# A change to a kernel

A Trainium2 kernel in raw Bass. Each change is traced through the code before it is run; then its result is given, and at the end why.

## The inputs

From the reference program:

~~~python
kernel_name = 'mk_perceiver_d1_seqx_r2_b5b8dc'
~~~

The reference program's inputs, by name, type and shape:

~~~text
x: float32 [2, 128, 2048]
ctx_4096: float32 [2, 2048, 2048]
L0_xattn_x1_scale: float32 [1]
L0_xattn_x1_zp: float32 [1]
L0_xattn_x2_scale: float32 [1]
L0_xattn_x2_zp: float32 [1]
L0_attn_Wq: float32 [2048, 2048]
L0_attn_Wkv: float32 [2048, 128]
L0_attn_Wo: float32 [2048, 2048]
L0_ffn_qweight: int32 [256, 2048]
L0_ffn_qzeros: int32 [16, 256]
L0_ffn_scales: float32 [16, 2048]
L0_ffn_bias: float32 [2048]
~~~

## The kernel

This version passes the check below. Parts that the changes do not touch are left out, as marked.

~~~python
import numpy as np
import concourse.bass as bass
from concourse import mybir
from contextlib import ExitStack
F32 = mybir.dt.float32
F32R = mybir.dt.float32r
BF16 = mybir.dt.bfloat16
U8 = mybir.dt.uint8
U16 = mybir.dt.uint16
I32 = mybir.dt.int32
ALU = mybir.AluOpType
ACT = mybir.ActivationFunctionType
AXX = mybir.AxisListType.X
P = 128
B = 2
D = 2048
KT = D // P
CH = 512
NCH = D // CH
HEADS = 32
DH = D // HEADS
GRP = 4
PAIRS = KT // GRP
UNITS = B * GRP
EPS = 1e-5
QSHIFT = 128.0
MASKED = -3.0e38
RING = 4
CTX_RING = 2 * RING
Q8 = 8
BITS = 4
GROUPSIZE = 128
QROWS = D * BITS // 32
HALVES = QROWS // P
PACK = 32 // BITS
PER_GROUP = GROUPSIZE // PACK
CTX_TILES = B * KT
GROUPS = D // GROUPSIZE
NPAIR = KT // 2
HALF = P // 2
CORR_AT = (0, 16, 33)
BIAS_AT = (32, 49)
W_Q, W_O, W_F, W_END = 0, 16, 32, 48
USED = list(range(W_O + 3)) + [W_O + 4, W_O + 3] + list(range(W_O + 5, W_END))
def slot_of(w):
    return w % RING if w < W_O else (w - W_O) % (RING + 1)
def before_in_slot(w):
    if w < W_O + RING:
        return w - RING
    return W_O - 1 if w == W_O + RING else w - RING - 1
def slopes():
    start = 2.0 ** (-2.0 ** (-(np.log2(HEADS) - 3)))
    return [float(np.float32(start ** (i + 1))) for i in range(HEADS)]
def perceiver(nc, x, ctx_in, s1, z1, s2, z2, wq, wkv, wo, qweight, qzeros, scales, bias, out):
    ctx_pairs = ctx_in.rearrange("b (t p e) n -> (b t) p e n", p=P, e=2)
    wq_rows = wq.rearrange("(p t) n -> p t n", t=KT)
    wkv_rows = wkv.rearrange("(p t) n -> p t n", t=KT)
    wo_rows = wo.rearrange("(t p) n -> p t n", p=P)
    with ExitStack() as ec:
        def sb(name, shape, dt):
            return ec.enter_context(nc.sbuf_tensor(name, shape, dt))
        def sem(name):
            return ec.enter_context(nc.semaphore(name))
        resid = sb("resid", [P, B, D], F32)
        work = sb("work", [P, B, D], F32)
        with nc.sbuf_tensor("nib_pad", [P, D], F32), nc.sbuf_tensor("nib_a", [P, D], F32) as nib_a, \
                nc.sbuf_tensor("raw_fifth", [P, D], F32) as raw_fifth, \
                nc.sbuf_tensor("corr_r", [P, D], F32R) as corr_r:
            pass
        with nc.sbuf_tensor("corr_pad", [P, 3, D], F32), nc.sbuf_tensor("corr_rows", [P, D], F32) as corr_rows:
            pass
        xt = sb("xt", [P, 2, KT, B * P], F32R)
        xt_hi, xt_lo = xt[:, 0], xt[:, 1]
        with nc.sbuf_tensor("ctx_more", [P, RING, D], F32) as ctx_more:
            pass
        w_hi = sb("w_hi", [P, RING, D], F32R)
        with nc.sbuf_tensor("raw", [P, RING, D], F32) as raw:
            pass
        w_lo = sb("w_lo", [P, RING, D], F32R)
        scale = sb("scale", [P, HALVES, D], F32)
        with nc.sbuf_tensor("a16", [P, B, D], BF16) as a16, nc.sbuf_tensor("a8", [P, B, D], U8) as a8:
            pass
        with nc.sbuf_tensor("kv_pad", [P, D], F32), nc.sbuf_tensor("kv_raw", [P, D], F32) as kv_raw, \
                nc.sbuf_tensor("at", [P, KT, B * P], BF16) as at, nc.sbuf_tensor("q16", [P, 2, D], BF16) as q16:
            pass
        hd = sb("hd", [P, 2, KT, B * P], F32R)
        hd_hi, hd_lo = hd[:, 0], hd[:, 1]
        with nc.sbuf_tensor("q8", [P, Q8, D], U8) as q8:
            pass
        with nc.sbuf_tensor("packed", [P, HALVES, D], I32) as packed:
            pass
        qt = sb("qt", [P, B, CH], F32)
        prob_t = sb("prob_t", [P, 2, 2 * CH], F32)
        k_rep = sb("k_rep", [P, B, 2, P], F32)
        v_rep = sb("v_rep", [P, B, 4, DH], F32)
        with nc.sbuf_tensor("sel", [P, NCH, P], F32R) as sel, nc.sbuf_tensor("colsum_hi", [P, CH], F32R) as colsum_hi, \
                nc.sbuf_tensor("colsum", [P, CH], F32R) as colsum:
            pass
        scale_hi = sb("scale_hi", [P, HALVES, D], BF16)
        kv_t = sb("kv_t", [P, B * P], F32)
        sums_hi = sb("sums_hi", [P, B * P], F32)
        v_rows = sb("v_rows", [P, B, DH], F32)
        slope = sb("slope", [P, GRP, 2], F32)
        kv_scale = sb("kv_scale", [P, 1], F32)
        ident = sb("ident", [P, P], F32)
        ident16 = sb("ident16", [P, P], BF16)
        ones16 = sb("ones16", [P, P], BF16)
        group_sum = sb("group_sum", [P, B, P], F32)
        rsum = sb("rsum", [P, B * P], F32R)
        prm_row = sb("prm_row", [1, 4], F32)
# ... lines 111 to 126 left out
        neg_mx = sb("neg_mx", [P, 2, 8], F32)
        den = sb("den", [P, 2, 8], F32)
        rden = sb("rden", [P, 2, 8], F32)
        part_lo = sb("part_lo", [P, 2], F32)
        part_sum = sb("part_sum", [P, 2, B], F32)
        row_no = sb("row_no", [P, 1], I32)
        lower_row = sb("lower_row", [P, 1], F32)
        sel_at = sb("sel_at", [P, 2, NCH], F32)
        sel_col = sb("sel_col", [P, NCH], F32)
        dif_hi = sb("dif_hi", [P, 1], F32R)
        dif_lo = sb("dif_lo", [P, 1], F32)
        kq = work[:, 0, 0:CH]
        kq_mask = work[:, 0, CH:2 * CH]
        prob_slots = [work[:, 1, 0:D // 2], work[:, 1, D // 2:D], work[:, 0, D // 2:D]]
        corr = corr_rows[:]
        corr_z = nib_a[:]
        corr_up = work[:, 0].bitcast(F32R)
        nib_slots = [nib_a[:], packed[:, 1], work[:, 0]] + [(nib_a[:], work[:, 1], work[:, 0])[m % 3]
                                                           for m in range(3, NPAIR)]
        zraw = kv_t[:].bitcast(I32)
        rsum_t = sums_hi[:]
        kv_hi_t = hd_hi.rearrange("p k m -> p (k m)")[:, 0:D]
        kv_lo_t = hd_hi.rearrange("p k m -> p (k m)")[:, D:2 * D]
        hi_slots = [w_hi[:, s] for s in range(RING)] + [xt_hi.rearrange("p k m -> p (k m)")[:, 0:D]]
        lo_slots = [w_lo[:, s] for s in range(RING)] + [xt_lo.rearrange("p k m -> p (k m)")[:, 0:D]]
        raw_slots = [raw[:, s] for s in range(RING)] + [raw_fifth[:]]
        ctx_slots = [raw[:, s] for s in range(RING)] + [ctx_more[:, s] for s in range(RING)]
        ctx_pair_slots = [t[:, s:s + 2] for t in (raw, ctx_more) for s in (0, 2)]
        bank = ec.enter_context(nc.psum_tensor("bank", [P, 8, CH], F32))
        x_loaded = [sem(f"x_loaded{b}") for b in range(B)]
        prm_loaded = sem("prm_loaded")
        prm_spread = sem("prm_spread")
        wkv_loaded = sem("wkv_loaded")
        ctx_loaded = [sem(f"ctx_loaded{s}") for s in range(CTX_RING // 2)]
        ALONE = 4
        ctx_last = [sem(f"ctx_last{e}") for e in range(ALONE)]
        w_loaded = [sem(f"w_loaded{s}") for s in range(RING + 1)]
        packed_loaded = [sem(f"packed_loaded{h}") for h in range(HALVES)]
        scales_loaded = [sem(f"scales_loaded{h}") for h in range(HALVES)]
        corr_loaded = sem("corr_loaded")
        bias_loaded = sem("bias_loaded")
        k_dup = sem("k_dup")
        v_dup = sem("v_dup")
        v_dup_act = sem("v_dup_act")
        v_out = sem("v_out")
        stored = sem("stored")
        idents_set = sem("idents_set")
        eps_set = sem("eps_set")
        pool_step = sem("pool_step")
        kq_set = sem("kq_set")
        dve_step = sem("dve_step")
        prm_set = sem("prm_set")
        var_set = sem("var_set")
        sd_set = sem("sd_set")
        a16_set = sem("a16_set")
        norm1 = sem("norm1")
        a8_set = sem("a8_set")
        at_done = sem("at_done")
        at_set = sem("at_set")
        ctx_q = sem("ctx_q")
        ctx_c = sem("ctx_c")
        ctx_mm = sem("ctx_mm")
        sel_rows = sem("sel_rows")
        sel_set = sem("sel_set")
# ... lines 191 to 196 left out
        hi_out = sem("hi_out")
        lo_out = sem("lo_out")
        w_hi_set = sem("w_hi_set")
        w_lo_set = sem("w_lo_set")
# ... lines 201 to 239 left out
        COLSUM_BANK = (4, 3)
        CTX_ORDER = ((3, 0, 1, 2), (0, 1, 2, 3))
        AT_BANK = 6
        Q_BANK = ((0, 1), (2, 3), (0, 1), (2, 3))
        KV_BANK = 7
        BLOCK_BANK = 4
        BLK = 32
        O_BANK = ((0, 1), (2, 3), (0, 1), (6, 7))
        HEADS_AT = bank[:, BLOCK_BANK:BLOCK_BANK + 4, 0:B * P]
        def tr_bank(n, g):
            if n == 0:
                return g % 3
            return (1, 2, 3, 5)[g] if n == 1 else 4 * (n % B) + g
        def nibble_values(m, e):
            return nib_slots[m].bitcast(BF16).rearrange("p (n e) -> p n e", e=2)[:, :, e]
        def arrivals(w):
            return 16 * sum(slot_of(v) == slot_of(w) for v in range(w + 1))
        def sum_copies(b):
            at = HALF * b + CORR_AT[1]
            return group_sum[:, b, at:at + 2 * (GROUPS + 1)].rearrange("p (k c) -> p k c", k=2)[:, :, 0:GROUPS]
        def sums_twice(b):
            return group_sum[:, b, HALF * b:HALF * b + GROUPS].unsqueeze(1).to_broadcast([P, 2, GROUPS])
        def slot_free(engine, w):
            if w >= RING:
                engine.wait_ge(w_used, USED.index(before_in_slot(w)) + 1)
        def attention_over(engine):
            engine.wait_ge(lo_out, 4 * B + UNITS)
        @block.sync
        def _(sp):
# ... lines 269 to 280 left out
            def load_granule(rows, base, w):
                slot_free(sp, w)
                n, kq = divmod(w - base, 4)
                sp.dma_start(raw_slots[slot_of(w)].rearrange("p (t n) -> p t n", t=4),
                             rows[:, 4 * kq:4 * kq + 4, n * CH:(n + 1) * CH]).then_inc(w_loaded[slot_of(w)], 16)
            for w in range(W_Q, W_O):
                if w < RING:
                    sp.wait_ge(ctx_q, CTX_TILES - CTX_RING + w + 1)
                if w == RING:
                    sp.wait_ge(a16_set, 2)
                    sp.dma_start(kv_raw[:].rearrange("p (t n) -> p t n", t=KT), wkv_rows).then_inc(wkv_loaded, 16)
                load_granule(wq_rows, W_Q, w)
                if w in (9, 13):
# ... lines 294 to 307 left out
            for at in [HALF * b + s for b in range(B) for s in BIAS_AT]:
                sp.dma_start(corr[at:at + 1, :], bias.unsqueeze(0)).then_inc(bias_loaded, 16)
            for w in range(W_O + 12, W_O + 14):
                load_granule(wo_rows, W_O, w)
# ... lines 312 to 324 left out
        def _(pool):
            steps = [0]
            def link(ins):
                steps[0] += 1
                ins.then_inc(pool_step, 1)
                pool.wait_ge(pool_step, steps[0])
# ... lines 331 to 368 left out
            for r in range(1, 4):
                rows = slice(BLK * r, BLK * r + BLK)
                link(nc.gpsimd.tensor_scalar(kq[rows], kq[rows], 1.0, float(BLK * r), ALU.mult, ALU.add))
            link(nc.gpsimd.tensor_scalar(kq_mask, kq, 0.0, MASKED, ALU.is_gt, ALU.mult))
            nc.gpsimd.tensor_tensor(kq, kq, kq_mask, ALU.add).then_inc(kq_set, 1)
            pool.wait_ge(k_dup, 8)
            pool.wait_ge(w_used, USED.index(W_O - 1) + 1)
# ... lines 376 to 378 left out
        def _(act):
            def sqrt_of(n):
                b = n % B
                act.wait_ge(var_set, n + 1)
                nc.scalar.activation(sd2[:, b:b + 1], mv[:, b, 1:2], ACT.Sqrt, bias=eps_col[:],
                                     scale=0.25).then_inc(sd_set, 1)
            def round_ctx(i):
                if i < CTX_TILES - ALONE:
                    act.wait_ge(ctx_loaded[i // 2 % len(ctx_pair_slots)], 16 * (i // CTX_RING + 1))
                else:
                    act.wait_ge(ctx_last[i - CTX_TILES + ALONE], 16)
                if i >= Q8:
                    act.wait_ge(ctx_c, i - Q8 + 1)
                nc.scalar.activation(q8[:, i % Q8], ctx_slots[i % CTX_RING], ACT.Identity, bias=prm[:, 3:4],
                                     scale=inv[:, 2:3]).then_inc(ctx_q, 1)
            def quantise_rows(b):
                act.wait_ge(norm1, b + 1)
                nc.scalar.activation(a8[:, b], work[:, b, :], ACT.Identity, bias=prm[:, 1:2],
                                     scale=inv[:, 0:1]).then_inc(a8_set, 1)
            def upper(n, g):
                b = n % B
                to = xt_hi if n < B else hd_hi
                act.wait_ge(tr_done, 4 * n + g + 1)
                nc.scalar.activation(to[:, 4 * g:4 * g + 4, b * P:(b + 1) * P],
                                     bank[:, tr_bank(n, g), :].rearrange("p (t m) -> p t m", t=4),
                                     ACT.Copy).then_inc(hi_out, 1)
            def upper_w(i):
                w = USED[i]
                s = slot_of(w)
                act.wait_ge(w_loaded[s], arrivals(w))
                if w < RING:
                    act.wait_ge(ctx_q, CTX_TILES - RING + w + 1)
                nc.scalar.activation(hi_slots[s], raw_slots[s], ACT.Copy).then_inc(w_hi_set, 1)
            def upper_scales(h):
                act.wait_ge(scales_loaded[h], 16 * (GROUPS // HALVES))
                nc.scalar.activation(scale_hi[:, h], scale[:, h], ACT.Copy).then_inc(scale_hi_set, 1)
            def exps(u):
                act.wait_ge(mx_set, u + 1)
                prob = prob_slots[u % 3]
                for h in range(2 * PAIRS):
                    c = slice(h * P, (h + 1) * P)
                    ins = nc.scalar.activation(prob[:, c], prob[:, c], ACT.Exp, scale=-1.0,
                                               bias=neg_mx[:, u % 2, h:h + 1], accum_out=den[:, u % 2, h:h + 1])
                ins.then_inc(exp_done, 1)
            def heads_hi(g):
                act.wait_ge(av_done, g + 1)
                nc.scalar.activation(hd_hi[:, 4 * g:4 * g + 4, :], HEADS_AT, ACT.Copy).then_inc(hi_out, B)
            for i, p in enumerate((s1, z1, s2, z2)):
                act.dma_start(prm_row[0:1, i:i + 1], p.unsqueeze(0)).then_inc(prm_loaded, 16)
            act.wait_ge(eps_set, 1)
            nc.scalar.activation(warm[:], eps_col[:], ACT.Sqrt)
            sqrt_of(0)
            act.wait_ge(prm_set, 1)
            round_ctx(0)
            quantise_rows(0)
            for i in range(1, 11):
                round_ctx(i)
            sqrt_of(1)
            round_ctx(11)
            round_ctx(12)
            quantise_rows(1)
            for i in range(13, KT + 7):
                round_ctx(i)
            sqrt_of(2)
            for i in range(KT + 7, KT + 9):
                round_ctx(i)
            for g in range(2):
                upper(0, g)
            for i in range(KT + 9, CTX_TILES):
                round_ctx(i)
            for w in range(4):
                upper_w(w)
            sqrt_of(3)
            act.wait_ge(wkv_loaded, 16)
            act.wait_ge(at_done, B)
            nc.scalar.activation(kv_hi_t, kv_raw[:], ACT.Copy).then_inc(kv_hi_set, 1)
            for g in range(4):
                upper(1, g)
            upper_w(4)
            upper_w(5)
            act.wait_ge(kv_out, 1)
            for i in range(4):
                for c in range(2):
                    nc.scalar.activation(k_rep[BLK * i:BLK * i + BLK, :, c, :],
                                         kv_t[BLK * c:BLK * c + BLK, :].rearrange("p (b k) -> p b k", b=B),
                                         ACT.Copy).then_inc(k_dup, 1)
            upper_w(6)
            act.wait_ge(v_out, 1)
            for j in range(4):
                for i in range(2, 4):
                    nc.scalar.activation(v_rep[BLK * i:BLK * i + BLK, :, j, :], v_rows[BLK * j:BLK * j + BLK],
                                         ACT.Copy).then_inc(v_dup_act, 1)
            nc.scalar.activation(warm[:], eps_col[:], ACT.Exp)
            for n in range(1, NCH + 1):
                ua, ub = 2 * n - 2, 2 * n - 1
                upper_w(4 * n + 3)
                exps(ua)
                exps(ub)
                upper_w(4 * n + 4)
                upper_w(4 * n + 5)
                heads_hi(n - 1)
                if n < NCH:
                    upper_w(4 * n + 6)
# ... lines 482 to 484 left out
            def less_eight(m):
                act.wait_ge(nib_set, m + 1)
                values = nib_slots[m]
                nc.scalar.activation(values.bitcast(BF16), values.bitcast(U16), ACT.Copy,
                                     bias=-8.0).then_inc(d8_set, 1)
            for w in range(W_O + 6, W_O + 13):
                upper_w(w)
            act.wait_ge(bias_loaded, 16 * 4)
            attention_over(act)
            nc.scalar.activation(corr_up, corr, ACT.Copy).then_inc(corr_hi, 1)
            for w in range(W_O + 13, W_O + 16):
                upper_w(w)
            def group_sums(b, groups):
                for g in groups:
                    rows = work[:, b, g * GROUPSIZE:(g + 1) * GROUPSIZE]
                    ins = nc.scalar.activation(rows, rows, ACT.Copy, accum_out=group_sum[:, b, HALF * b + g:HALF * b + g + 1])
                if g == GROUPS - 1:
                    ins.then_inc(rs_sum, 1)
                    act.wait_ge(rs_sum, b + 1)
                    nc.scalar.activation(sum_copies(b), sums_twice(b), ACT.Copy).then_inc(rs_rows, 1)
            less_eight(0)
            less_eight(1)
            sqrt_of(4)
            for g in range(4):
                upper(2, g)
            act.wait_ge(masks_set, 1)
            group_sums(0, range(12))
            sqrt_of(5)
# ... lines 513 to 520 left out
        def _(dve):
            steps = [0]
            def link(ins):
                steps[0] += 1
                ins.then_inc(dve_step, 1)
                dve.wait_ge(dve_step, steps[0])
            def moments(b, ins):
                link(ins)
                nc.vector.bn_aggr(mv[:, b, :], stats[:, b].rearrange("p c s -> p (c s)")).then_inc(var_set, 1)
            def stats_of(b, n):
                return nc.vector.bn_stats(stats[:, b, n, :], resid[:, b, n * CH:(n + 1) * CH])
            def reciprocal_sd(n):
                b = n % B
                dve.wait_ge(var_set, n + 1)
                nc.vector.tensor_scalar(var4[:, b:b + 1], mv[:, b, 1:2], 0.25, EPS / 4, ALU.mult, ALU.add)
                dve.wait_ge(sd_set, n + 1)
                link(nc.vector.reciprocal(nt[:, 0:1], sd2[:, b:b + 1]))
                link(nc.vector.scalar_tensor_tensor(out=nt[:, 1:2], in0=nt[:, 0:1], scalar=var4[:, b:b + 1],
                                                    in1=sd2[:, b:b + 1], op0=ALU.mult, op1=ALU.add))
                link(nc.vector.reciprocal(rstd[:, b:b + 1], nt[:, 1:2]))
            def normalise(b):
                return nc.vector.tensor_scalar(work[:, b, :], resid[:, b, :], mv[:, b, 0:1], rstd[:, b:b + 1],
                                               ALU.subtract, ALU.mult)
            def normalise_half(b, h):
                work_at, resid_at = (rows[:, b, :].rearrange("m (p t) -> m p t", t=KT)[:, :, KT // 2 * h:KT // 2 * (h + 1)]
                                     for rows in (work, resid))
                return nc.vector.tensor_scalar(work_at, resid_at, mv[:, b, 0:1], rstd[:, b:b + 1],
                                               ALU.subtract, ALU.mult)
            def remainder(n, g):
                b = n % B
                hi, lo = (xt_hi, xt_lo) if n < B else (hd_hi, hd_lo)
                dve.wait_ge(hi_out, 4 * n + g + 1 + (0 if n < B else UNITS))
                nc.vector.tensor_tensor(lo[:, 4 * g:4 * g + 4, b * P:(b + 1) * P],
                                        bank[:, tr_bank(n, g), :].rearrange("p (t m) -> p t m", t=4),
                                        hi[:, 4 * g:4 * g + 4, b * P:(b + 1) * P].bitcast(F32),
                                        ALU.subtract).then_inc(lo_out, 1)
            def first_upper(g):
                dve.wait_ge(tr_done, g + 1)
                dve.wait_ge(hi_out, g)
                nc.vector.tensor_copy(xt_hi[:, 4 * g:4 * g + 4, 0:P],
                                      bank[:, tr_bank(0, g), :].rearrange("p (t m) -> p t m", t=4)).then_inc(hi_out, 1)
            def remainder_w(i):
                s = slot_of(USED[i])
                dve.wait_ge(w_hi_set, i + 1)
                nc.vector.tensor_tensor(lo_slots[s], raw_slots[s], hi_slots[s].bitcast(F32),
                                        ALU.subtract).then_inc(w_lo_set, 1)
            dve.wait_ge(prm_spread, 1)
            link(nc.vector.tensor_copy(prm[:], bank[:, 5, 0:4]))
            link(nc.vector.reciprocal(inv[:], prm[:]))
            link(nc.vector.tensor_scalar(dif[:], prm[:], -1.0, QSHIFT, ALU.mult, ALU.add))
            link(nc.vector.tensor_tensor(ss[:], prm[:, 0:1], prm[:, 2:3], ALU.mult))
            nc.vector.tensor_scalar(kdd[:], dif[:, 1:2], dif[:, 3:4], float(D), ALU.mult, ALU.mult).then_inc(prm_set, 1)
            def selector():
                dve.wait_ge(sel_rows, 2)
                link(nc.vector.tensor_scalar(row_no[:], row_no[:], 16, None, ALU.bitwise_and))
                nc.vector.tensor_scalar(lower_row[:], row_no[:], -1.0 / 16, None, ALU.mult)
                link(nc.vector.tensor_copy(dif_hi[:], dif[:, 1:2]))
                link(nc.vector.tensor_tensor(dif_lo[:], dif[:, 1:2], dif_hi[:].bitcast(F32), ALU.subtract))
                link(nc.vector.tensor_scalar(sel_col[:], sel_at[:, 1], dif_lo[:], None, ALU.mult))
                link(nc.vector.scalar_tensor_tensor(out=sel_col[:], in0=sel_at[:, 0], scalar=dif_hi[:].bitcast(F32),
                                                    in1=sel_col[:], op0=ALU.mult, op1=ALU.add))
                for n in range(NCH):
                    ins = nc.vector.tensor_scalar(sel[:, n, :], ones16[:], sel_col[:, n:n + 1], None, ALU.mult)
                ins.then_inc(sel_set, 1)
            def lower_rows():
                dve.wait_ge(idents_set, 4)
                dve.wait_ge(masks_set, 1)
                halves = ident[:].rearrange("p (b c) -> p b c", b=B)
                for x, (start, stop) in enumerate(((CORR_AT[1], CORR_AT[2]), (CORR_AT[2], BIAS_AT[1]))):
                    link(nc.vector.tensor_reduce(part_sum[:, x, :], halves[:, :, start:stop], AXX, ALU.add))
                    nc.vector.scalar_tensor_tensor(out=part_lo[:, x:x + 1], in0=part_sum[:, x, 0:1], scalar=-1.0,
                                                   in1=part_sum[:, x, 1:2], op0=ALU.mult,
                                                   op1=ALU.subtract).then_inc(part_set, 1)
            def first_moments(b):
                dve.wait_ge(x_loaded[b], 16)
                for n in range(NCH):
                    ins = stats_of(b, n)
                moments(b, ins)
            def normalise_first(b):
                reciprocal_sd(b)
                normalise(b).then_inc(norm1, 1)
            def shift_first(b):
                dve.wait_ge(a8_set, b + 1)
                nc.vector.tensor_scalar(a16[:, b, :], a8[:, b, :], -QSHIFT, None, ALU.add, ALU.add,
                                        accum_out=rowsum[:, b:b + 1]).then_inc(a16_set, 1)
                dve.wait_ge(a16_set, b + 1)
            def add_row_term(b):
                link(nc.vector.tensor_scalar(rowterm[:, b:b + 1], rowsum[:, b:b + 1], dif[:, 3:4], kdd[:],
                                             ALU.mult, ALU.add))
                link(nc.vector.tensor_scalar(rowterm[:, b:b + 1], rowterm[:, b:b + 1], ss[:], None, ALU.mult))
                link(nc.vector.tensor_scalar(resid[:, b, :], resid[:, b, :], rowterm[:, b:b + 1], None, ALU.add))
            def first_t_out(b):
                dve.wait_ge(at_done, b + 1)
                for h in range(2):
                    nc.vector.tensor_copy(at[:, 8 * h:8 * h + 8, b * P:(b + 1) * P],
                                          bank[:, AT_BANK + h, :].bitcast(BF16).rearrange("p (t m) -> p t m", t=8)
                                          ).then_inc(at_set, 1)
            def convert_ctx(i):
                dve.wait_ge(ctx_q, i + 1)
                if i >= 2:
                    dve.wait_ge(ctx_mm, i - 1)
                nc.vector.tensor_scalar(q16[:, i % 2], q8[:, i % Q8], -QSHIFT, None, ALU.add).then_inc(ctx_c, 1)
            def colsums(b):
                dve.wait_ge(ctx_mm, KT * (b + 1))
                link(nc.vector.tensor_copy(colsum_hi[:], bank[:, COLSUM_BANK[b], :]))
                nc.vector.scalar_tensor_tensor(out=colsum[:], in0=colsum_hi[:].bitcast(F32), scalar=lower_row[:],
                                               in1=bank[:, COLSUM_BANK[b], :], op0=ALU.mult,
                                               op1=ALU.add).then_inc(colsum_out, 1)
            def first_residual(b, n):
                c = slice(n * CH, (n + 1) * CH)
                dve.wait_ge(ctx_done, NCH * b + CTX_ORDER[b].index(n) + 1)
                nc.vector.scalar_tensor_tensor(out=resid[:, b, c], in0=bank[:, 4 * b + n, :], scalar=ss[:],
                                               in1=resid[:, b, c], op0=ALU.mult, op1=ALU.add).then_inc(resid1, 1)
            def first_stats(b, n):
                dve.wait_ge(resid1, NCH * b + CTX_ORDER[b].index(n) + 1)
                return stats_of(b, n)
            first_moments(0)
            normalise_first(0)
            selector()
            shift_first(0)
            convert_ctx(0)
            lower_rows()
            first_t_out(0)
            convert_ctx(1)
            convert_ctx(2)
            add_row_term(0)
            for i in range(3, 7):
                convert_ctx(i)
            first_moments(1)
# ... lines 650 to 677 left out
            for g in range(2, 4):
# ... lines 679 to 681 left out
                convert_ctx(KT + 5 + 2 * g)
            for i in range(KT + 12, CTX_TILES):
                convert_ctx(i)
            colsums(1)
# ... lines 686 to 696 left out
            dve.wait_ge(kv_hi_set, 1)
            nc.vector.tensor_tensor(kv_lo_t, kv_raw[:], kv_hi_t.bitcast(F32), ALU.subtract).then_inc(kv_lo_set, 1)
            remainder_w(4)
            remainder_w(5)
            def q_blocks(u):
                n, b = divmod(u, B)
                if b == 0:
                    dve.wait_ge(q_done, n + 1)
                else:
                    dve.wait_ge(w_used, USED.index(W_Q + 4 * n + 3) + 1)
                if u >= 2:
                    dve.wait_ge(score_done, n)
                nc.vector.transpose(qt[:, u % 2, :].rearrange("p (m r q) -> p r m q", m=4, r=4),
                                    bank[:, Q_BANK[n][b], :].rearrange("p (r m d) -> p r m d", r=4, m=4)
                                    ).then_inc(qt_set, 1)
# ... lines 712 to 714 left out
            nc.vector.scalar_tensor_tensor(out=kv_t[:], in0=bank[:, KV_BANK, B * P:2 * B * P], scalar=kv_scale[:],
                                           in1=kv_t[:], op0=ALU.mult, op1=ALU.add).then_inc(kv_out, 1)
            q_blocks(0)
            dve.wait_ge(vt_done, 1)
# ... lines 719 to 726 left out
            def lower_scales(h):
                dve.wait_ge(scale_hi_set, h + 1)
                nc.vector.tensor_tensor(scale[:, h], scale[:, h], scale_hi[:, h], ALU.subtract).then_inc(scale_set, 1)
# ... lines 730 to 744 left out
            def maxima(u):
                dve.wait_ge(score_out, u + 1)
                nc.vector.tensor_reduce(neg_mx[:, u % 2, :], prob_slots[u % 3].rearrange("p (h k) -> p h k", k=P), AXX,
                                        ALU.min).then_inc(mx_set, 1)
            def over_sum(u):
                dve.wait_ge(exp_done, u + 1)
                link(nc.vector.reciprocal(rden[:, u % 2, :], den[:, u % 2, :]))
                heads = prob_slots[u % 3].rearrange("p (h k) -> p h k", k=P)
                nc.vector.tensor_tensor(heads, heads, rden[:, u % 2, :].unsqueeze(2).to_broadcast([P, 2 * PAIRS, P]),
                                        ALU.mult).then_inc(prob_set, 1)
            def prob_blocks(u):
                dve.wait_ge(prob_set, u + 1)
                if u >= 2:
                    dve.wait_ge(av_done, u // B)
                nc.vector.transpose(prob_t[:, u % 2, :], prob_slots[u % 3]).then_inc(prob_t_set, 1)
            def heads_lo(g):
                dve.wait_ge(hi_out, 4 * B + B * (g + 1))
                nc.vector.tensor_tensor(hd_lo[:, 4 * g:4 * g + 4, :], HEADS_AT, hd_hi[:, 4 * g:4 * g + 4, :].bitcast(F32),
                                        ALU.subtract).then_inc(lo_out, B)
            for n in range(1, NCH + 1):
                ua, ub = 2 * n - 2, 2 * n - 1
# ... lines 766 to 788 left out
            def second_residual(n, b):
                c = slice(n * CH, (n + 1) * CH)
                if b == 0:
                    dve.wait_ge(o_done, n + 1)
                else:
                    dve.wait_ge(w_used, USED.index(W_O + 4 * n + 3) + 1)
                nc.vector.tensor_tensor(resid[:, b, c], bank[:, O_BANK[n][b], :], resid[:, b, c],
                                        ALU.add).then_inc(resid2, 1)
                dve.wait_ge(resid2, B * n + b + 1)
                return stats_of(b, n)
            def nibbles(m):
                h, s = divmod(m, 4)
                dve.wait_ge(packed_loaded[h], 16)
                if m in (2, 4):
                    dve.wait_ge(tr_done, 4 * (m // 2 + 2))
                    dve.wait_ge(rs_sum, m // 2)
                elif m >= 3:
                    dve.wait_ge(f_lo_set, 2 * (m - 3) + 2)
                nc.vector.tensor_scalar(nib_slots[m].bitcast(I32), packed[:, h, :], BITS * s, 0x000F000F,
                                        ALU.logical_shift_right, ALU.bitwise_and).then_inc(nib_set, 1)
            def ffn_upper(j):
                m, e = divmod(j, 2)
                dve.wait_ge(d8_set, m + 1)
                slot_free(dve, W_F + j)
                nc.vector.tensor_tensor(hi_slots[slot_of(W_F + j)], nibble_values(m, e), scale_hi[:, m // 4, :],
                                        ALU.mult).then_inc(f_hi_set, 1)
            def ffn_lower(j):
                m, e = divmod(j, 2)
                nc.vector.tensor_tensor(lo_slots[slot_of(W_F + j)], nibble_values(m, e), scale[:, m // 4, :],
                                        ALU.mult).then_inc(f_lo_set, 1)
# ... lines 819 to 829 left out
            remainder_w(W_O + 8)
            link(nc.vector.tensor_scalar(corr_z[rows, :], zi, -1.0, 7.0, ALU.mult, ALU.add))
            remainder_w(W_O + 9)
            nc.vector.tensor_tensor(corr[rows, :], corr[rows, :], corr_z[rows, :], ALU.mult).then_inc(corr_set, 1)
# ... lines 834 to 840 left out
            nc.vector.scalar_tensor_tensor(out=corr_r[:], in0=corr_up.bitcast(F32), scalar=part_lo[:, 0:1],
                                           in1=corr, op0=ALU.mult, op1=ALU.add).then_inc(corr_split, 1)
            remainder_w(W_O + 14)
            nibbles(0)
# ... lines 845 to 867 left out
            for j in range(3, KT):
                ffn_upper(j)
                if j == 3:
# ... lines 871 to 873 left out
                    nc.vector.scalar_tensor_tensor(out=rsum[:], in0=rsum_t, scalar=part_lo[:, 1:2],
                                                   in1=bank[:, 7, 0:B * P], op0=ALU.mult,
                                                   op1=ALU.add).then_inc(rs_out, 1)
                ffn_lower(j)
                if j % 2 == 0 and 3 <= j // 2 + 1 < NPAIR:
                    nibbles(j // 2 + 1)
            for b in range(B):
                for n in range(NCH):
                    c = slice(n * CH, (n + 1) * CH)
                    dve.wait_ge(ffn_done, NCH * b + n + 1)
                    nc.vector.tensor_tensor(resid[:, b, c], bank[:, 4 * b + n, :], resid[:, b, c],
                                            ALU.add).then_inc(final_set, 1)
        @block.tensor
        def _(pe):
            mm = nc.tensor.matmul
            def first_transposes(b):
                pe.wait_ge(a16_set, b + 1)
                for k in range(KT):
                    ins = nc.tensor.transpose(bank[:, AT_BANK + k // 8, :].bitcast(BF16)[:, (k % 8) * P:(k % 8 + 1) * P],
                                              a16[:, b].rearrange("m (t p e) -> m t e p", p=P, e=2)[:, k // 2, k % 2],
                                              ident16[:])
                ins.then_inc(at_done, 1)
            def ctx_tile(b, k):
                i = KT * b + k
                start, stop = k == 0, k == KT - 1
                pe.wait_ge(ctx_c, i + 1)
                for n in range(NCH):
                    mm(bank[:, 4 * b + n, :], at[:, k, b * P:(b + 1) * P], q16[:, i % 2, n * CH:(n + 1) * CH],
                       start=start, stop=False)
                if start and b == 1:
                    pe.wait_ge(resid1, 1)
                for n in range(NCH):
                    r = P // NCH * n
                    ins = mm(bank[r:r + P // NCH, COLSUM_BANK[b], :], ones16[:, 0:P // NCH],
                             q16[:, i % 2, n * CH:(n + 1) * CH], start=start, stop=stop)
                ins.then_inc(ctx_mm, 1)
            def zero_point(b):
                pe.wait_ge(colsum_out, b + 1)
                for n in CTX_ORDER[b]:
                    mm(bank[:, 4 * b + n, :], sel[:, n, :], colsum[:], start=False,
                       stop=True).then_inc(ctx_done, 1)
            def transposes(n, tiles=range(KT)):
                b = n % B
                if n == 1:
                    pe.wait_ge(norm_half, 1)
                else:
                    pe.wait_ge(norm_set, n + 1)
                for t in tiles:
                    g = t // 4
                    if n == 1 and t == KT // 2:
                        pe.wait_ge(norm_set, n + 1)
                    if n < B:
                        rows = work[:, b, :].rearrange("m (p t) -> m t p", t=KT)[:, t, :]
                    else:
                        h, r = divmod(t, PACK)
                        j = r // 2 + 4 * (r % 2)
                        rows = work[:, b, :].rearrange("m (h p j) -> m h j p", h=HALVES, j=PACK)[:, h, j, :]
                    if n == 0 and t == 12:
                        pe.wait_ge(lo_out, 1)
                    if n == 1 and t == 0:
                        pe.wait_ge(colsum_out, B)
                    ins = nc.tensor.transpose(bank[:, tr_bank(n, g), (t % 4) * P:(t % 4 + 1) * P], rows, ident[:])
                    if t % 4 == 3:
                        ins.then_inc(tr_done, 1)
            def three_products(out_bank, x_hi, x_lo, w, c, first, last):
                hi, lo = hi_slots[slot_of(w)], lo_slots[slot_of(w)]
                mm(bank[:, out_bank, :], x_hi, hi[:, c], start=first, stop=False)
                mm(bank[:, out_bank, :], x_hi, lo[:, c], start=False, stop=False)
                return mm(bank[:, out_bank, :], x_lo, hi[:, c], start=False, stop=last)
            def q_by_upper(w, b):
                pe.wait_ge(w_hi_set, w + 1)
                pe.wait_ge(lo_out, 4 * (b + 1))
                if b == 1:
                    pe.wait_ge(resid1, B * NCH)
                for x_part in (xt_hi, xt_lo):
                    for t in range(4):
                        k = 4 * (w - W_Q) + t
                        mm(bank[:, Q_BANK[0][b], :], x_part[:, k, b * P:(b + 1) * P],
                           hi_slots[slot_of(w)][:, t * CH:(t + 1) * CH], start=k == 0 and x_part is xt_hi, stop=False)
            def q_by_lower(w, b):
                if w < 2:
                    pe.wait_ge(w_lo_pool, w + 1)
                else:
                    pe.wait_ge(w_lo_set, w - 1)
                for t in range(4):
                    k = 4 * (w - W_Q) + t
                    ins = mm(bank[:, Q_BANK[0][b], :], xt_hi[:, k, b * P:(b + 1) * P],
                             lo_slots[slot_of(w)][:, t * CH:(t + 1) * CH], start=False, stop=k == KT - 1)
                if b == B - 1:
                    ins.then_inc(w_used, 1)
                elif k == KT - 1:
                    ins.then_inc(q_done, 1)
            def q_granule(w, b, tiles=range(4)):
# ... lines 967 to 970 left out
                for t in tiles:
                    k, m = 4 * kq + t, slice(b * P, (b + 1) * P)
                    ins = three_products(Q_BANK[n][b], xt_hi[:, k, m], xt_lo[:, k, m], w, slice(t * CH, (t + 1) * CH),
                                         k == 0, k == KT - 1)
                if t < 3:
                    return
                if b == B - 1:
                    ins.then_inc(w_used, 1)
                elif kq == 3:
                    ins.then_inc(q_done, 1)
            def kv_by_upper(b):
                pe.wait_ge(kv_hi_set, 1)
                pe.wait_ge(lo_out, 4 * (b + 1))
                pe.wait_ge(resid1, B * NCH)
                m = slice(b * P, (b + 1) * P)
                for k in range(KT):
                    mm(bank[:, KV_BANK, :].rearrange("p (x m) -> p x m", x=2)[:, :, m], kv_hi_t[:, k * P:(k + 1) * P],
                       xt[:, :, k, m], start=b == 0 and k == 0, stop=False)
            def kv_by_lower():
                pe.wait_ge(kv_lo_set, 1)
                for k in range(KT):
                    ins = mm(bank[:, KV_BANK, 0:B * P], kv_lo_t[:, k * P:(k + 1) * P], xt_hi[:, k, :],
                             start=False, stop=k == KT - 1)
                ins.then_inc(kv_done, 1)
            def value_rows():
                pe.wait_ge(kv_out, 1)
                for b in range(B):
                    ins = nc.tensor.transpose(bank[:, KV_BANK, B * P + b * DH:B * P + (b + 1) * DH],
                                              kv_t[DH:P, b * P:(b + 1) * P], ident[DH:P, DH:P])
                ins.then_inc(vt_done, 1)
            def scores(g):
                pe.wait_ge(qt_set, B * (g + 1))
                if g == 0:
                    pe.wait_ge(v_out, 1)
                    pe.wait_ge(k_dup, 8)
                else:
                    pe.wait_ge(lo_out, 4 * B + B * g)
                for b in range(B):
                    heads = qt[:, b, :].rearrange("p (e c m) -> p e c m", e=2, c=2)
                    for e in range(2):
                        for c in range(2):
                            for i in range(4):
                                rows = slice(BLK * i, BLK * i + BLK)
                                ins = mm(bank[:, BLOCK_BANK + i, (2 * b + e) * P:(2 * b + e + 1) * P], heads[rows, e, c],
                                         k_rep[rows, b, c, :], start=c == 0, stop=c == 1)
                ins.then_inc(score_done, 1)
            def attend(g):
# ... lines 1018 to 1021 left out
                for b in range(B):
                    probs = prob_t[:, b, :].rearrange("p (e i j q) -> p e j i q", e=2, i=4, j=4)
                    pe.wait_ge(prob_t_set, B * g + b + 1)
                    for j in range(4):
                        for e in range(2):
                            for r in range(4):
                                rows = slice(BLK * r, BLK * r + BLK)
                                ins = mm(bank[e * DH:(e + 1) * DH, BLOCK_BANK + r, b * P + BLK * j:(b + 1) * P],
                                         v_rep[rows, b, j, :], probs[rows, e, j, j:], start=j == 0, stop=j == 3)
                ins.then_inc(av_done, 1)
            def o_granule(i, b):
# ... lines 1033 to 1035 left out
                if n == 0:
                    pe.wait_ge(lo_out, 4 * B + B * kq + b + 1)
                    if kq == 0:
                        pe.wait_ge(qt_set, B * (NCH - 2) + b + 1)
                elif kq == 0 and n == 1:
                    pe.wait_ge(qt_set, B * (NCH - 1) + b + 1)
                elif kq == 0:
                    pe.wait_ge(lo_out, 4 * B + UNITS)
                    pe.wait_ge(resid2, B * (n - 2) + b + 1)
                for t in range(4):
                    k, m = 4 * kq + t, slice(b * P, (b + 1) * P)
                    ins = three_products(O_BANK[n][b], hd_hi[:, k, m], hd_lo[:, k, m], w, slice(t * CH, (t + 1) * CH),
                                         k == 0, k == KT - 1)
                if b == B - 1:
                    ins.then_inc(w_used, 1)
                elif kq == 3:
                    ins.then_inc(o_done, 1)
            def sums_transposed():
                pe.wait_ge(rs_rows, B)
                pe.wait_ge(lo_out, 4 * B + UNITS + 8)
                for b in range(B):
                    ins = nc.tensor.transpose(bank[:, 7, b * P:(b + 1) * P], group_sum[:, b, :], ident[:])
                ins.then_inc(rs_done, 1)
            def f_part(j, b, n, part):
                left, right = ((hd_hi, hi_slots), (hd_lo, hi_slots), (hd_hi, lo_slots))[part]
                return mm(bank[:, 4 * b + n, :], left[:, j, b * P:(b + 1) * P],
                          right[slot_of(W_F + j)][:, n * CH:(n + 1) * CH],
                          start=part == 0 and j == 0, stop=part == 2 and j == KT - 1)
            def f_by_upper(j, b, chunks=range(NCH)):
                pe.wait_ge(f_hi_set, j + 1)
                pe.wait_ge(lo_out, 4 * B + UNITS + 4 * (b + 1))
                for part in range(2):
                    for n in chunks:
                        f_part(j, b, n, part)
            def f_by_lower(j, b, chunks=range(NCH)):
                pe.wait_ge(f_lo_set, j + 1)
                for n in chunks:
                    ins = f_part(j, b, n, 2)
                if b == B - 1 and n == NCH - 1:
                    ins.then_inc(w_used, 1)
            def f_granule(j, b, chunks=range(NCH)):
                f_by_upper(j, b, chunks)
                f_by_lower(j, b, chunks)
            def f_last_granule(b):
                pe.wait_ge(f_lo_set, KT)
                for n in range(NCH):
                    for part in range(3):
                        ins = f_part(KT - 1, b, n, part)
                    ins.then_inc(ffn_done, 1)
            def correction():
                for n in range(NCH):
                    for b in range(B):
                        rows = slice(b * P // 2, (b + 1) * P // 2)
                        mm(bank[:, 4 * b + n, :], rsum[rows, b * P:(b + 1) * P], corr_r[rows, n * CH:(n + 1) * CH],
                           start=False, stop=False)
            pe.wait_ge(idents_set, 1)
            pe.wait_ge(prm_loaded, 16 * 4)
            mm(bank[:, 5, 0:4], one_cols[:], prm_row[:], start=True, stop=True).then_inc(prm_spread, 1)
            pe.wait_ge(idents_set, 4)
            first_transposes(0)
            pe.wait_ge(at_set, 2)
# ... lines 1097 to 1196 left out
_INS = ['x', 'ctx_4096', 'L0_xattn_x1_scale', 'L0_xattn_x1_zp', 'L0_xattn_x2_scale', 'L0_xattn_x2_zp',
        'L0_attn_Wq', 'L0_attn_Wkv', 'L0_attn_Wo', 'L0_ffn_qweight', 'L0_ffn_qzeros', 'L0_ffn_scales', 'L0_ffn_bias']
def kernel(**inputs):
# ... lines 1200 to 1205 left out
    for name in _INS:
        a = _np.ascontiguousarray(inputs[name])
        arrays[f"in_{name}"] = a
        args.append(nc.dram_tensor(f"in_{name}", a.shape, _mybir.dt.from_np(a.dtype), kind="ExternalInput").ap())
    args.append(nc.dram_tensor("out_x", (B, P, D), _mybir.dt.float32, kind="ExternalOutput").ap())
# ... lines 1211 to 1214 left out
~~~

## The check

Each version is built for the chip and then run in the instruction-level simulator with its race detector on. The run must end, and the outputs must be finite and agree with the reference within bounds. A version can fail by a data race, a semaphore race, a deadlock, NaN or inf, wrong values, a read of memory that it has not written, or a refusal by the build. The simulator fills memory that was never written with NaN and refuses most reads of bytes that still belong to an earlier tile. The race detector takes semaphore waits and drains, with what follows from them, as order. Queue order serves between TensorE's matmuls and transposes, except in the row-tile case below; on another engine it does not order a compute instruction's write after an earlier compute instruction's read, whatever the distance. It also counts as data races, when nothing orders them, two engines on one PSUM bank and 32-partition quadrant, reads included; two matmuls from different row tiles of one tiling mode into one bank and quadrant; and two Pool instructions in which different Q7 cores both read or both write the same 16 partitions, the cores being counted from each operand's start partition. A wait on an engine's compute instruction covers its earlier compute instructions. Most reads of SBUF or PSUM bytes last written under another tensor's name are refused, padding included.

## Change 1, to the kernel above

~~~diff
--- before.py
+++ after.py
@@ -80,7 +80,7 @@
         scale = sb("scale", [P, HALVES, D], F32)
         with nc.sbuf_tensor("a16", [P, B, D], BF16) as a16, nc.sbuf_tensor("a8", [P, B, D], U8) as a8:
             pass
-        with nc.sbuf_tensor("kv_pad", [P, D], F32), nc.sbuf_tensor("kv_raw", [P, D], F32) as kv_raw, \
+        with nc.sbuf_tensor("q16_more", [P, 2, D], BF16) as q16_more, nc.sbuf_tensor("kv_raw", [P, D], F32) as kv_raw, \
                 nc.sbuf_tensor("at", [P, KT, B * P], BF16) as at, nc.sbuf_tensor("q16", [P, 2, D], BF16) as q16:
             pass
         hd = sb("hd", [P, 2, KT, B * P], F32R)
@@ -151,6 +151,7 @@
         lo_slots = [w_lo[:, s] for s in range(RING)] + [xt_lo.rearrange("p k m -> p (k m)")[:, 0:D]]
         raw_slots = [raw[:, s] for s in range(RING)] + [raw_fifth[:]]
         ctx_slots = [raw[:, s] for s in range(RING)] + [ctx_more[:, s] for s in range(RING)]
+        q16_slots = [t[:, s] for t in (q16, q16_more) for s in range(2)]
         ctx_pair_slots = [t[:, s:s + 2] for t in (raw, ctx_more) for s in (0, 2)]
         bank = ec.enter_context(nc.psum_tensor("bank", [P, 8, CH], F32))
         x_loaded = [sem(f"x_loaded{b}") for b in range(B)]
@@ -451,6 +452,7 @@
             sqrt_of(3)
             act.wait_ge(wkv_loaded, 16)
             act.wait_ge(at_done, B)
+            act.wait_ge(ctx_mm, CTX_TILES)
             nc.scalar.activation(kv_hi_t, kv_raw[:], ACT.Copy).then_inc(kv_hi_set, 1)
             for g in range(4):
                 upper(1, g)
@@ -617,9 +619,9 @@
                                           ).then_inc(at_set, 1)
             def convert_ctx(i):
                 dve.wait_ge(ctx_q, i + 1)
-                if i >= 2:
-                    dve.wait_ge(ctx_mm, i - 1)
-                nc.vector.tensor_scalar(q16[:, i % 2], q8[:, i % Q8], -QSHIFT, None, ALU.add).then_inc(ctx_c, 1)
+                if i >= len(q16_slots):
+                    dve.wait_ge(ctx_mm, i - len(q16_slots) + 1)
+                nc.vector.tensor_scalar(q16_slots[i % len(q16_slots)], q8[:, i % Q8], -QSHIFT, None, ALU.add).then_inc(ctx_c, 1)
             def colsums(b):
                 dve.wait_ge(ctx_mm, KT * (b + 1))
                 link(nc.vector.tensor_copy(colsum_hi[:], bank[:, COLSUM_BANK[b], :]))
@@ -898,14 +900,14 @@
                 start, stop = k == 0, k == KT - 1
                 pe.wait_ge(ctx_c, i + 1)
                 for n in range(NCH):
-                    mm(bank[:, 4 * b + n, :], at[:, k, b * P:(b + 1) * P], q16[:, i % 2, n * CH:(n + 1) * CH],
+                    mm(bank[:, 4 * b + n, :], at[:, k, b * P:(b + 1) * P], q16_slots[i % len(q16_slots)][:, n * CH:(n + 1) * CH],
                        start=start, stop=False)
                 if start and b == 1:
                     pe.wait_ge(resid1, 1)
                 for n in range(NCH):
                     r = P // NCH * n
                     ins = mm(bank[r:r + P // NCH, COLSUM_BANK[b], :], ones16[:, 0:P // NCH],
-                             q16[:, i % 2, n * CH:(n + 1) * CH], start=start, stop=stop)
+                             q16_slots[i % len(q16_slots)][:, n * CH:(n + 1) * CH], start=start, stop=stop)
                 ins.then_inc(ctx_mm, 1)
             def zero_point(b):
                 pe.wait_ge(colsum_out, b + 1)
@@ -1063,7 +1065,7 @@
                           start=part == 0 and j == 0, stop=part == 2 and j == KT - 1)
             def f_by_upper(j, b, chunks=range(NCH)):
                 pe.wait_ge(f_hi_set, j + 1)
-                pe.wait_ge(lo_out, 4 * B + UNITS + 4 * (b + 1))
+                pe.wait_ge(lo_out, 4 * B + UNITS + 4 * b + j // 4 + 1)
                 for part in range(2):
                     for n in chunks:
                         f_part(j, b, n, part)
~~~

### Trace

1. The diff, hunk by hunk.
 - `kv_pad` (F32 `[P, D]`, 8192 B) becomes `q16_more` (BF16 `[P, 2, D]`, 8192 B), the first tensor of the scoped group before `hd`.
 - `q16_slots` lists four slots: q16[0], q16[1], q16_more[0], q16_more[1].
 - ACT gains `act.wait_ge(ctx_mm, CTX_TILES)` before the `kv_hi_t` copy.
 - `convert_ctx` rotates over four slots; its reuse wait becomes `ctx_mm >= i - 3` from i = 4.
 - `ctx_tile` reads `q16_slots[i % 4]` in both matmul loops.
 - `f_by_upper` waits on `lo_out` at `16 + 4*b + j//4 + 1` in place of `16 + 4*(b+1)`.

2. Space and operands. The group stays 4 x 8192 = 32768 B, equal to `hd` (2·16·256·4 B). `q16_more[:, s]` is a `[P, 2048]` bf16 SBUF tensor, the shape and dtype of the old operand, written by VectorE and streamed by TensorE. Nothing here is illegal and no space is added.

3. Slot rotation. Tile 0 goes to q16[0], 1 to q16[1], 2 to q16_more[0], 3 to q16_more[1], and 4 to q16[0] again after `ctx_mm >= 1`. Tile 7 reuses slot 3 after `ctx_mm >= 4`, so tile 3 has been read. Tile 31 waits for 28, which covers tile 27. Against itself the ring is correct, and each read waits `ctx_c >= i + 1`.

4. The later owner of those bytes. `kv_hi_t` is the first 8192 B of `hd_hi`, exactly `q16_more`. Does the ACT copy overwrite slots still being streamed? The added wait for `ctx_mm >= 32` closes that. Can it hang? `sqrt_of(3)` just before it waits `var_set` 4, fed by the residual of b = 1, whose `zero_point(1)` needs `colsum_out` 2, set behind `dve.wait_ge(ctx_mm, KT * (b + 1))` = 32. The value 32 has been reached already, so no cycle arises.

5. The earlier owner. The preceding statement allocates `a16` (`[P, B, D]` BF16, 8192 B) and `a8` (4096 B), then closes the scope. The next group begins at the same address. So `a16` lies on the old `kv_pad`, and `a8` on the start of `kv_raw`. Two existing waits agree: SP waits `a16_set` 2 (the reader of `a8`) before loading `kv_raw`, and ACT waits `at_done` B (the reader of `a16`) before writing `kv_hi_t`. Hence q16_more[0] is `a16[:, 0]` (bytes 0 to 4095) and q16_more[1] is `a16[:, 1]` (4096 to 8191).

6. Slot 2 against `a16[:, 0]`. `shift_first(0)` writes it, `first_transposes(0)` reads it and sets `at_done`. DVE issues `first_t_out(0)`, which waits `at_done >= 1`, before `convert_ctx(2)`. That wait closes this half.

7. Slot 3 against `a16[:, 1]`. DVE issues `for i in range(3, 7): convert_ctx(i)` before `first_moments(1)`; tile 3 goes into q16_more[1]. `shift_first(1)` must come after `first_moments(1)`, because it waits `a8_set` 2, set by `quantise_rows(1)`, which waits `norm1` 2. It writes `a16[:, 1]`, the same bytes, long after slot 3 has begun to carry context tiles. Its only wait is `dve.wait_ge(a8_set, b + 1)`.

8. Does anything order that write after PE's read of the last slot 3 tile? Let that tile be j, with j % 4 == 3 (3, 7 or 11). Its completion is `ctx_mm >= j + 1`. A convert gives DVE that knowledge only from i = j + 4, which is itself the next slot 3 tile. Through ACT, `a8_set` carries `norm1` and `ctx_c`, and `ctx_c` counts conversions, not matmuls. `colsums(0)` would bring `ctx_mm` 16; whether it precedes `shift_first(1)` is in omitted lines. ACT's order, with `quantise_rows(1)` right after `round_ctx(12)`, places the shift well before tile 16. With the printed waits, DVE's write and PE's streaming read of the same bytes are unordered.

9. The other direction. `first_transposes(1)` reads `a16[:, 1]` on PE, and a later slot 3 conversion overwrites it behind `ctx_mm >= i - 3` only. Whether `first_t_out(1)` is issued earlier on DVE is left out. Depending on placement, a context matmul may also meet bytes last written under the other name, which would be refused. That is a second face of the same overlap.

10. `f_by_upper`, data first. `lo_out` counts 8 for n < 2, 8 from `heads_lo`, then one per `remainder(2 + b, g)`. Tile j lies in group g = j//4, so `16 + 4*b + g + 1` covers `hd_hi` and `hd_lo` of tile j if b = 0 goes first. The data reads hold.

11. `f_by_upper`, banks. `tr_bank(2, g)` is g, and `f_part(j, 0, n, ...)` writes bank n with `start` at j = 0. At j = 0, b = 0 the wait is now 17 where it was 20. `remainder(2, 1..3)` read banks 1 to 3 on DVE, and 17 does not show them finished. A matmul into bank 1 could meet that read, which the Trainium skill's PSUM page calls a collision for two engines on one bank and quadrant. `f_hi_set` could still order it if `ffn_upper(0)` is issued after those remainders; that order is in omitted lines. So this is a possible second fault of the same kind.

12. Weighing. The ACT wait and the ring count are sound. The overlap of q16_more[1] with `a16[:, 1]` comes first in time: an unordered DVE write and PE read, early in the context loop. The relaxed `lo_out` wait may add a PSUM bank conflict much later. A refused read under another name is the rival outcome, dependent on timing. The forecast is a data race.

Verdict before the run: it fails with a data race (chance of passing: 4 in 100).

### Result

The version failed with a data race.

~~~text
RaceCondition: Single-core race (core 0)
WRITE(a16) without proper synchronization with prior op READ(q16_more) which is PE instruction #110, but this WRITE is only synchronized with PE instructions through #89.
Prior Instruction I-1530 :  PE Matmult out=[dt.float32@bank_set+2048:[[4096, 32], [1, 512]]] in=[dt.bfloat16@q16_more_set+2048:[[4096, 128], [1, 512]], dt.bfloat16@ones16_set:[[128, 128], [1, 32]]] start_tensor_calc=False stop_tensor_calc=False tile_size=(128, 32) tile_position=(0, 0) 
Current Instruction I-837 : DVE TensorScalarPtr wait:S[a8_set]>=2 out=[dt.bfloat16@a16_set+2048:[[4096, 128], [1, 2048]], dt.float32@rowsum_set+1:[[2, 128], [1, 1]]] in=[dt.uint8@a8_set+2048:[[4096, 128], [1, 2048]], -128] op0=AluOpType.add reverse0=False op1=AluOpType.add reverse1=False apply_transpose=False is_tensor_scalar_addr=False is_scalar_tensor_tensor=False is_tensor_tensor_scan=False negate_second_output=False  update:S[a16_set]++1
~~~

## Trying a fix

Steps 7 and 8 hold: the message's `a16_set+2048` written by I-837 is `q16_more_set+2048`, slot 3, whose read is PE #110; DVE knows PE only through #89. Only `q16_more[:, 0]` is already free. Step 11's bank slip is mended in `f_by_upper` too.

~~~diff
--- before.py
+++ after.py
@@ -152,5 +152,5 @@
         raw_slots = [raw[:, s] for s in range(RING)] + [raw_fifth[:]]
         ctx_slots = [raw[:, s] for s in range(RING)] + [ctx_more[:, s] for s in range(RING)]
-        q16_slots = [t[:, s] for t in (q16, q16_more) for s in range(2)]
+        q16_slots = [q16[:, 0], q16[:, 1], q16_more[:, 0]]
         ctx_pair_slots = [t[:, s:s + 2] for t in (raw, ctx_more) for s in (0, 2)]
         bank = ec.enter_context(nc.psum_tensor("bank", [P, 8, CH], F32))
@@ -1066,5 +1066,5 @@
             def f_by_upper(j, b, chunks=range(NCH)):
                 pe.wait_ge(f_hi_set, j + 1)
-                pe.wait_ge(lo_out, 4 * B + UNITS + 4 * b + j // 4 + 1)
+                pe.wait_ge(lo_out, 4 * B + UNITS + 4 * b + max(j // 4, *chunks) + 1)
                 for part in range(2):
                     for n in chunks:
~~~

Three slots leave `a16[:, 1]` alone, and `at_done >= 1` precedes tile 2's write over `a16[:, 0]`. Lengths follow the list, so reuse waits become `ctx_mm >= i - 2`; space is unchanged. The `lo_out` wait covers tile j and every bank in `chunks`, reaching 20 and 24 for full calls. The remaining risk is an order in left-out lines that leaned on the old two-slot wait or on the full count in partial calls. Chance of passing: 85 in 100.

The patched version passed the check.

The pass confirms that keeping context tiles out of `a16[:, 1]` removes the reported race; the patched version was not run on a chip. The patch cures the fault and gives up the fourth slot, leaving three. For calls over all chunks, `max(j // 4, *chunks)` also restores the old counts, 20 and 24, so any relaxation is left to partial calls, and whether there are any is in left-out lines. That hunk was not tested alone, and its need is not proven.

## Why change 1 failed

Different engines synchronise only through semaphores, as the Trainium skill's overview states. A count of conversions covers only the PE reads that DVE's waits up to then, with what follows from them, had covered; here DVE is ordered through PE #89, and the reported read is #110. Before the change the bytes belonged to `kv_pad`, which is never accessed, so in this phase only `a16` used them. On a chip, the unordered write could have made PE stream row data as context; no chip run shows it.

The trace in hindsight. Steps 5, 7 and 8 decided it: the address overlap, the single `a8_set` wait, and the finding that slot 3's last read is covered only by the convert four tiles later.

Step 8 inferred the place of `shift_first(1)` from ACT's order, because the DVE lines are left out. Step 9 rested on left-out lines and was not tested; the patched version removes its subject, since no context tile enters `q16_more[:, 1]`. Step 11's bank conflict also depends on left-out order and was not tested by itself. In the patched version the wait covers the highest bank in `chunks`, which removes that doubt.

To carry over. When a rotating buffer takes over padding inside overlapping scopes, find every other tensor at those bytes and check each part's writes and reads against the new traffic. A reuse wait that is right within the ring does not by itself order the older tensor's later write.
